# A change to a kernel

A Trainium2 kernel in raw Bass. Each change is traced through the code before it is run; then its result is given, and at the end why.

## The inputs

From the reference program:

~~~python
kernel_name = 'mk_flamingo_gated_d1_seqx_r4_6d3a7f'
~~~

The reference program's inputs, by name, type and shape:

~~~text
x: float32 [16, 128, 256]
ctx_1024: float32 [16, 128, 256]
g_xattn: float32 [1]
g_ffn: float32 [1]
L0_xattn_Wq: float32 [256, 256]
L0_xattn_Wk: float32 [256, 256]
L0_xattn_Wv: float32 [256, 256]
L0_xattn_Wo: float32 [256, 256]
L0_ffn_w1: float32 [1024, 256]
L0_ffn_conv_w: float32 [1024, 1, 3]
L0_ffn_conv_b: float32 [1024]
L0_ffn_w2: float32 [256, 1024]
~~~

## The kernel

This version passes the check below. Parts that the changes do not touch are left out, as marked.

~~~python
from contextlib import ExitStack
import concourse.bass as bass
from concourse import mybir
F32 = mybir.dt.float32
F32R = mybir.dt.float32r
BF16 = mybir.dt.bfloat16
ALU = mybir.AluOpType
ACT = mybir.ActivationFunctionType
AX = mybir.AxisListType
P = 128
NB = 16
D = 256
KD = D // P
NH = 16
DH = D // NH
HID = 1024
NC_ = HID // P
NG = 4
GH = NH // NG
ROW = P // NG
VW = DH + 1
AVW = P
SB = 4
GT = SB * P
NGRP = NB // SB
F_LAG = SB + 2
F_STEP = NC_ // SB
EPS_LN = 1e-5
EPS_Q = 1e-5
QMAX = 127.0
WARM = 14
PIECES = 4
ROUND = 12582912.0
def wait(eng, sem, value):
    if isinstance(value, int) and value <= 0:
        return
    eng.wait_ge(sem, value)
def apart(eng, passed):
    eng.sem_inc(passed, 1)
def build(nc, x, ctxT, wqT, wkT, wvT, woT, w1T, w2T, cwb, gates, out):
    with ExitStack() as stack:
        def sb(name, shape, dt=F32):
            return stack.enter_context(nc.sbuf_tensor(name, shape, dt))
        def ps(name, cols):
            return stack.enter_context(nc.psum_tensor(name, [P, cols], F32))
        def sem(name):
            return stack.enter_context(nc.semaphore(name))
# ... lines 48 to 50 left out
        head_mask = sb("head_mask", [P, 2])
# ... lines 52 to 56 left out
        wq = sb("wq", [P, KD * D])
        wk = sb("wk", [P, KD * D])
        wv = sb("wv", [P, KD * D])
        wo = sb("wo", [P, KD * D])
        w1f = sb("w1f", [P, KD * HID])
        w2f = sb("w2f", [P, NC_ * D])
        w1q = sb("w1q", [P, KD * HID], BF16)
        w2q = sb("w2q", [P, NC_ * D], BF16)
# ... lines 65 to 72 left out
        cin = [sb(f"cin{i}", [P, KD * P]) for i in range(2)]
# ... lines 74 to 77 left out
        rstd1 = sb("rstd1", [P, 1])
        xn = [sb(f"xn{i}", [P, D]) for i in range(2)]
        xnT = sb("xnT", [P, KD * P])
        QT = [sb(f"QT{i}", [P, KD * P]) for i in range(2)]
        KT = [sb(f"KT{i}", [P, KD * 2 * P]) for i in range(2)]
        QTr = sb("QTr", [P, KD * P], F32R)
        KTr = sb("KTr", [P, KD * 2 * P], F32R)
        V = [sb(f"V{i}", [P, (NH - 1) * VW + AVW]) for i in range(2)]
        smax = sb("smax", [P, NH])
        negmax = sb("negmax", [P, P], BF16)
        maxT = [sb(f"maxT{i}", [P, P], BF16) for i in range(2)]
        prob = [sb(f"prob{g}", [P, GH * P]) for g in range(NG)]
        rden = sb("rden", [P, NH])
        att = sb("att", [P, D])
        attT = sb("attT", [P, KD * P])
        stats2 = sb("stats2", [P, 6])
        mv2 = sb("mv2", [P, 2])
        var2 = sb("var2", [P, 1])
        rstd2 = sb("rstd2", [P, 1])
# ... lines 97 to 101 left out
        deq = sb("deq", [P, NB * P])
        hid = [sb(f"hid{i}", [P, GT]) for i in range(2)]
        y = sb("y", [P, NGRP * NC_ * GT])
        z = [sb(f"z{i}", [P, HID]) for i in range(2)]
        zmax = [sb(f"zmax{i}", [P, 4]) for i in range(2)]
        zdeq = [sb(f"zdeq{i}", [P, 1]) for i in range(SB)]
        zq = [sb(f"zq{i}", [P, HID]) for i in range(2)]
        zqT = [sb(f"zqT{i}", [P, HID], BF16) for i in range(2)]
        ps_max2 = ps("ps_max2", 1024)
        ps_max = [ps_max2[:, 0:512], ps_max2[:, 512:1024]]
# ... lines 112 to 115 left out
        ps_k, ps_v = ps_proj[:, 0:256], ps_proj[:, 256:512]
        ps_xT, ps_q = ps_proj[:, 512:768], ps_proj[:, 768:1024]
        ps_maxT = ps_score[:, 0:P // 2].bitcast(BF16)
        shared = [ps_proj[:, 512:1024], ps_h[:, :]]
        ps_aT, ps_o = [b[:, 0:256] for b in shared], [b[:, 256:512] for b in shared]
# ... lines 121 to 129 left out
        c_in = [sem(f"c_in{i}") for i in range(2)]
        wk_in, wv_in, wq_in, wo_in = sem("wk_in"), sem("wv_in"), sem("wq_in"), sem("wo_in")
# ... lines 132 to 138 left out
            sem("st1_done"), sem("mv1_done"), sem("var1_done"), sem("rstd1_done"), sem("xn_done"))
        xT_ready, xT_done, kv_ready, k_done, v_done, q_ready, q_done = (
            sem("xT_ready"), sem("xT_done"), sem("kv_ready"), sem("k_done"), sem("v_done"), sem("q_ready"), sem("q_done"))
        kr_done, qr_done, max_ready, max_done, neg_hi, neg_done, mT_ready, mT_done = (
            sem("kr_done"), sem("qr_done"), sem("max_ready"), sem("max_done"), sem("neg_hi"),
            sem("neg_done"), sem("mT_ready"), sem("mT_done"))
        score_ready, exp_done, av_ready, rden_done, att_done, aT_ready, aT_done, o_ready = (
            sem("score_ready"), sem("exp_done"), sem("av_ready"), sem("rden_done"), sem("att_done"),
# ... lines 147 to 156 left out
        w1q_done, w2q_done, zqT_half = sem("w1q_done"), sem("w2q_done"), sem("zqT_half")
        gp_passed, dve_passed, act_passed = sem("gp_passed"), sem("dve_passed"), sem("act_passed")
        stored, const_ones, mask_done = sem("stored"), sem("const_ones"), sem("mask_done")
        block = stack.enter_context(nc.Block())
        def late_tiles(j, k):
            n = NC_ // SB
            first = 2 * n * (j - SB // 2) + n * k
            return range(first, first + n)
        def loads(b, p):
            return 8 * (b - p) + 16
        @block.sync
        def _(sp):
            def load_x(b, p):
                wait(sp, xn_done, b - 1)
                sp.dma_start(xin[p][:, :], x[bass.ds(b * P, P), :]).then_inc(x_in[p], 16)
            def load_c(b, p):
                wait(sp, kv_ready, b - 1)
                sp.dma_start(cin[p][:, :], ctxT[bass.ds(b * P, P), :]).then_inc(c_in[p], 16)
            tiled = "(k p) n -> p k n"
            def load_w(dst, src, k, done):
                sp.dma_start(dst[:, :].rearrange("p (k n) -> p k n", k=k), src.rearrange(tiled, p=P)).then_inc(done, 16)
            load_x(0, 0)
            load_c(0, 0)
            load_w(wk, wkT, KD, wk_in)
            load_w(wv, wvT, KD, wv_in)
            load_w(wq, wqT, KD, wq_in)
            load_x(1, 1)
            load_c(1, 1)
            sp.dma_start(gate_row[:, :], gates).then_inc(gate_in, 16)
            load_w(w1f, w1T, KD, w1_in)
            load_x(2, 0)
            load_w(w2f, w2T, NC_, w2_in)
            load_w(wo, woT, KD, wo_in)
            load_c(2, 0)
            load_x(3, 1)
            sp.dma_start(conv[:, :], cwb).then_inc(small_in, 16)
            sp.dma_start(xres[:, :].rearrange("p (b n) -> p b n", b=NB),
                         x.rearrange("(b p) n -> p b n", p=P)).then_inc(xres_in, 16)
            load_c(3, 1)
            with sp.Fori(4, NB - 1, 2) as i:
                for p in range(2):
                    load_x(i + p, p)
                    load_c(i + p, p)
            with sp.Fori(0, NB) as v:
                sp.wait_ge(res_done, v + 1)
                sp.dma_start(out[bass.ds(v * P, P), :], xres[:, bass.ds(v * D, D)]).then_inc(stored, 16)
            sp.wait_ge(stored, 16 * NB)
        @block.gpsimd
        def _(gp):
            gp.memset(ident[:, :], 0.0).then_inc(ident_zero, 1)
            gp.memset(minus_half[:, :], -0.5).then_inc(const_done, 1)
            gp.memset(minus_round[:, :], -ROUND).then_inc(const_done, 1)
            gp.memset(plus_round[:, :], ROUND).then_inc(const_done, 1)
            gp.wait_ge(ident_zero, 1)
            gp.affine_select(out=ident[:, :], in_=ident[:, :], compare_op=ALU.not_equal, fill=1.0, base=0,
                             pattern=[[-1, P]], channel_multiplier=1).then_inc(ident_done, 1)
            gp.wait_ge(const_done, 1)
            def inv_std(b, mv, var, rstd, mv_done, var_done, rstd_done):
                gp.wait_ge(mv_done, b + 1)
                apart(gp, gp_passed)
                gp.tensor_scalar(var[:, :], mv[:, 1:2], EPS_LN, None, ALU.add).then_inc(var_done, 1)
                gp.wait_ge(var_done, b + 1)
                gp.tensor_tensor(rstd[:, :], var[:, :], minus_half[:, :], ALU.pow).then_inc(rstd_done, 1)
            def inv_std1(b):
                inv_std(b, mv1, var1, rstd1, mv1_done, var1_done, rstd1_done)
            def inv_std2(b):
                inv_std(b, mv2, var2, rstd2, mv2_done, var2_done, rstd2_done)
            def round_qk(b, p):
                gp.wait_ge(k_done, b + 1)
                wait(gp, max_ready, NG * b)
                apart(gp, gp_passed)
                gp.tensor_copy(KTr[:, :], KT[p][:, :]).then_inc(kr_done, 1)
                gp.wait_ge(q_done, b + 1)
                apart(gp, gp_passed)
                gp.tensor_copy(QTr[:, :], QT[p][:, :]).then_inc(qr_done, 1)
            def step(b, p, a=True, ln=True, c=True):
                if ln:
                    inv_std1(b + 2)
                if a:
                    round_qk(b + 1, 1 - p)
                if c:
                    inv_std2(b - 1)
            inv_std1(0)
            inv_std1(1)
            step(0, 0, c=False)
            step(1, 1)
            with gp.Fori(2, NB - 3, 2) as i:
                step(i, 0)
                step(i + 1, 1)
            step(NB - 2, 0, ln=False)
            step(NB - 1, 1, a=False, ln=False)
            inv_std2(NB - 1)
        @block.tensor
        def _(pe):
            def x_transpose(b, p):
                pe.wait_ge(xn_done, b + 1)
                wait(pe, q_done, b)
                wait(pe, x1_done, b - 2)
                wait(pe, xq_done, b - 3)
                for t in range(KD):
                    mm = pe.transpose(ps_xT[:, t * P:(t + 1) * P], xn[p][:, t * P:(t + 1) * P], ident[:, :])
                mm.then_inc(xT_ready, 1)
            def project_k(b, p):
                pe.wait_ge(c_in[p], loads(b, p))
                wait(pe, v_done, b)
                for t in range(KD):
                    for k in range(KD):
                        pe.matmul(ps_k[:, t * P:(t + 1) * P], wk[:, k * D + t * P:k * D + (t + 1) * P],
                                  cin[p][:, k * P:(k + 1) * P], start=(k == 0), stop=(k == KD - 1))
            def project_v(b, p):
                for k in range(KD):
                    mm = pe.matmul(ps_v, cin[p][:, k * P:(k + 1) * P], wv[:, k * D:(k + 1) * D],
                                   start=(k == 0), stop=(k == KD - 1))
                mm.then_inc(kv_ready, 1)
            def project_q(b):
                pe.wait_ge(xT_done, b + 1)
                for t in range(KD):
                    for k in range(KD):
                        mm = pe.matmul(ps_q[:, t * P:(t + 1) * P], wq[:, k * D + t * P:k * D + (t + 1) * P],
                                       xnT[:, k * P:(k + 1) * P], start=(k == 0), stop=(k == KD - 1))
                mm.then_inc(q_ready, 1)
            def row_scores(b, g):
                pe.wait_ge(kr_done, b + 1)
                pe.wait_ge(qr_done, b + 1)
                wait(pe, max_done, NG * b + g - 1)
                rows = slice(g * ROW, (g + 1) * ROW)
                for t in range(KD):
                    mm = pe.matmul(ps_max[g % 2][:, t * 2 * P:(t + 1) * 2 * P], QTr[rows, t * P:(t + 1) * P],
                                   KTr[rows, t * 2 * P:(t + 1) * 2 * P], start=True, stop=True)
                mm.then_inc(max_ready, 1)
            def max_transpose(b):
                pe.wait_ge(neg_done, b + 1)
                wait(pe, exp_done, NG * b - 1)
                pe.transpose(ps_maxT, negmax[:, :], ident16[:, :]).then_inc(mT_ready, 1)
            def scores(b, p, g):
                pe.wait_ge(k_done, b + 1)
                pe.wait_ge(q_done, b + 1)
                pe.wait_ge(mT_done, b + 1)
                wait(pe, exp_done, NG * b + g - 1)
                rows = slice(g * ROW, (g + 1) * ROW)
                for j in range(GH):
                    t = j // 2
                    o = ps_score[:, (g % 2) * 512 + j * P:(g % 2) * 512 + (j + 1) * P]
                    pe.matmul(o, KT[p][rows, j * P:(j + 1) * P], QT[p][rows, t * P:(t + 1) * P],
                              start=True, stop=False)
                    mm = pe.matmul(o, pick_w[rows, j * P:(j + 1) * P], maxT[p][rows, :], start=False, stop=True)
                mm.then_inc(score_ready, 1)
            def weigh(b, p, g):
                pe.wait_ge(exp_done, NG * b + g + 1)
                if g == 0:
                    pe.wait_ge(v_done, b + 1)
                    wait(pe, att_done, b)
                for j in range(GH):
                    h = GH * g + j
                    mm = pe.matmul(ps_av[:, h * VW:h * VW + AVW], prob[g][:, j * P:(j + 1) * P],
                                   V[p][:, h * VW:h * VW + AVW], start=True, stop=True)
                mm.then_inc(av_ready, 1)
            def att_transpose(b, late=0):
                pe.wait_ge(att_done, b + 1)
                if late:
                    pe.wait_ge(hid_done, 1 + NC_ * (NGRP - 1))
                elif isinstance(b, int) and b + 3 > NB:
                    pe.wait_ge(xq_done, b - 1)
                else:
                    pe.wait_ge(q_done, b + 3)
                for t in range(KD):
                    mm = pe.transpose(ps_aT[late][:, t * P:(t + 1) * P], att[:, t * P:(t + 1) * P], ident[:, :])
                mm.then_inc(aT_ready, 1)
            def project_out(b, late=0):
                pe.wait_ge(aT_done, b + 1)
                for t in range(KD):
                    mm = pe.matmul(ps_o[late], attT[:, t * P:(t + 1) * P], wo[:, t * D:(t + 1) * D],
                                   start=(t == 0), stop=(t == KD - 1))
                mm.then_inc(o_ready, 1)
            def int_transpose(b, late=0):
                pe.wait_ge(diag_done, b + 1)
                pe.wait_ge(x1_done, min(b + 2, NB) if isinstance(b, int) else b + 2)
                if late:
                    wait(pe, xq_done, b)
                for k in range(KD):
                    pe.transpose(ps_xqT[late][:, k * P:(k + 1) * P], xq[:, k * P:(k + 1) * P], ident16[:, :])
                pe.matmul(ps_deq[late], ones[:, :], deq_diag[:, :], start=True, stop=True).then_inc(xq_ready, 1)
            def step(b, p, a=True, proj=True, c=True, d=True, extra=lambda k: None):
                n, np_ = b + 1, 1 - p
                if a and proj:
                    x_transpose(n, np_)
                    project_k(n, np_)
                max_transpose(b)
                if a and proj:
                    project_v(n, np_)
                    project_q(n)
                extra(0)
                scores(b, p, 0)
                if c:
                    att_transpose(b - 1)
                scores(b, p, 1)
                weigh(b, p, 0)
                if a:
                    row_scores(n, 0)
                if c:
                    project_out(b - 1)
                extra(1)
                scores(b, p, 2)
                weigh(b, p, 1)
                if a:
                    row_scores(n, 1)
                extra(2)
                scores(b, p, 3)
                if d:
                    int_transpose(b - 2)
                weigh(b, p, 2)
                if a:
                    row_scores(n, 2)
                extra(3)
                weigh(b, p, 3)
                if a:
                    row_scores(n, 3)
            def hidden(G, c):
                pe.wait_ge(hid_done, 1 + NC_ * G + c)
                pe.wait_ge(xq_done, SB * (G + 1))
                for k in range(KD):
                    mm = pe.matmul(ps_h[:, :], w1q[:, k * HID + c * P:k * HID + (c + 1) * P],
                                   xqT[:, bass.ds(k * NB * P + G * GT, GT)],
                                   start=(k == 0), stop=(k == KD - 1))
                mm.then_inc(h_ready, 1)
            def tiles(G, quarter, n=F_STEP):
                def place(k):
                    for i in range(n):
                        if i * SB // n == k:
                            hidden(G, n * quarter + i)
                return place
            pe.wait_ge(ident_done, 1)
            for i in range(WARM):
                pe.matmul(ps_av[:, 0:P], ident[:, :], ident[:, :], start=True, stop=True)
            x_transpose(0, 0)
            pe.wait_ge(wk_in, 16)
            project_k(0, 0)
            pe.wait_ge(wv_in, 16)
            project_v(0, 0)
            pe.wait_ge(wq_in, 16)
            project_q(0)
            project_k(1, 1)
            x_transpose(1, 1)
            row_scores(0, 0)
            project_v(1, 1)
            row_scores(0, 1)
            project_q(1)
            row_scores(0, 2)
            row_scores(0, 3)
            pe.wait_ge(gate_in, 16)
            pe.wait_ge(const_ones, 1)
            pe.wait_ge(v_done, 2)
            pe.matmul(ps_setup[:, 0:2], ones[0:1, :], gate_row[:, :], start=True, stop=True)
            pe.wait_ge(abs_done, 1)
            pe.matmul(ps_setup[:, 2:4], ones[:, :], abs_sum[:, :], start=True, stop=True).then_inc(sums_ready, 1)
            pe.wait_ge(ident16_done, 1)
            pe.wait_ge(pick_w_done, 1)
            pe.wait_ge(v_ones, 2)
            step(0, 0, proj=False, c=False, d=False)
            pe.wait_ge(wo_in, 16)
            pe.wait_ge(gate_done, 1)
            pe.wait_ge(mean_done, 1)
            step(1, 1, d=False)
            for b in range(2, F_LAG):
                step(b, b % 2)
            pe.wait_ge(w1q_done, PIECES)
            with pe.Fori(0, NGRP - 2) as G:
                for q in range(SB):
# ... lines 425 to 427 left out
            def z_transpose(G, j):
                pe.wait_ge(z_done, SB * G + j + 1)
                for c in range(NC_):
                    mm = pe.transpose(ps_z[j % 2][:, c * P:(c + 1) * P], z[j % 2][:, c * P:(c + 1) * P], ident[:, :])
                mm.then_inc(zT_ready, 1)
            def zq_transpose(G, j):
                pe.wait_ge(zq_done, SB * G + j + 1)
                for c in range(NC_):
                    mm = pe.transpose(ps_zq[:, c * P:(c + 1) * P], zq[j % 2][:, c * P:(c + 1) * P], ident[:, :])
                mm.then_inc(zqT_ready, 1)
            def project_down(v, j):
                wait(pe, res_done, v)
                pe.wait_ge(zqT_done, v + 1)
                pe.wait_ge(zqT_half, v + 1)
                for c in range(NC_):
                    mm = pe.matmul(ps_f, zqT[j % 2][:, c * P:(c + 1) * P], w2q[:, c * D:(c + 1) * D],
                                   start=(c == 0), stop=(c == NC_ - 1))
                mm.then_inc(f_ready, 1)
# ... lines 446 to 468 left out
            pe.wait_ge(xq_done, NB - 2)
            pe.wait_ge(w2q_done, PIECES)
            z_transpose(0, 0)
            slots(0, first=True, extra=last_work)
# ... lines 473 to 475 left out
            project_down(NB - 1, 1)
        @block.scalar
        def _(act):
            def x_copy(b):
                act.wait_ge(xT_ready, b + 1)
                act.activation(xnT[:, :], ps_xT, ACT.Copy).then_inc(xT_done, 1)
            def kv_copy(b, p):
                act.wait_ge(kv_ready, b + 1)
                wait(act, score_ready, NG * (b - 1))
                wait(act, kr_done, b - 1)
                for e in range(2):
                    ac = act.activation(KT[p][:, :].rearrange("p (t e k) -> p t e k", t=KD, e=2)[:, :, e, :],
                                        ps_k.rearrange("p (t k) -> p t k", t=KD), ACT.Copy,
                                        scale=head_mask[:, e:e + 1])
                ac.then_inc(k_done, 1)
                wait(act, av_ready, NG * (b - 1))
                act.activation(V[p][:, 0:NH * VW].rearrange("p (h w) -> p h w", w=VW)[:, :, 0:DH],
                               ps_v.rearrange("p (h w) -> p h w", w=DH), ACT.Copy).then_inc(v_done, 1)
            def q_copy(b, p):
                act.wait_ge(q_ready, b + 1)
                wait(act, qr_done, b - 1)
                act.activation(QT[p][:, :], ps_q, ACT.Copy).then_inc(q_done, 1)
            def max_copy(b, p):
                act.wait_ge(mT_ready, b + 1)
                act.activation(maxT[p][:, :], ps_maxT, ACT.Copy).then_inc(mT_done, 1)
            def exponent(b, g):
                act.wait_ge(score_ready, NG * b + g + 1)
                wait(act, av_ready, NG * (b - 1) + g + 1)
                act.activation(prob[g][:, :], ps_score[:, (g % 2) * 512:(g % 2 + 1) * 512], ACT.Exp,
                               scale=DH ** -0.5).then_inc(exp_done, 1)
            def att_copy(b, late=0):
                act.wait_ge(aT_ready, b + 1)
                wait(act, o_ready, b)
                act.activation(attT[:, :], ps_aT[late], ACT.Copy).then_inc(aT_done, 1)
            def step(b, p, a=True, proj=True, c=True, extra=lambda k: None):
                n, np_ = b + 1, 1 - p
                if a and proj:
                    x_copy(n)
                max_copy(b, p)
                if a and proj:
                    kv_copy(n, np_)
                    q_copy(n, np_)
                extra(0)
                exponent(b, 0)
                if c:
                    att_copy(b - 1)
                exponent(b, 1)
                extra(1)
                exponent(b, 2)
                extra(2)
                exponent(b, 3)
                extra(3)
                extra(4)
            def middle_tap(G, c):
                act.wait_ge(hid_done, NC_ * G + c + 2)
                apart(act, act_passed)
                act.activation(y[:, bass.ds((G * NC_ + c) * GT, GT)], hid[c % 2][:, :], ACT.Identity,
                               bias=conv[:, 4 * c + 3:4 * c + 4],
                               scale=conv[:, 4 * c + 1:4 * c + 2]).then_inc(tap1_done, 1)
            def tiles(G, quarter, n=F_STEP):
                def place(k):
                    for i in range(n):
                        if i * SB // n + 1 == k:
                            middle_tap(G, n * quarter + i)
                return place
            x_copy(0)
            act.wait_ge(mask_done, 1)
            act.wait_ge(v_ones, 2)
            kv_copy(0, 0)
            q_copy(0, 0)
            act.wait_ge(w1_in, 16)
            act.activation(y[:, 0:KD * HID], w1f[:, :], ACT.Abs, accum_out=abs_sum[:, 0:1])
            x_copy(1)
            kv_copy(1, 1)
            q_copy(1, 1)
            act.wait_ge(w2_in, 16)
            act.activation(y[:, KD * HID:2 * KD * HID], w2f[:, :], ACT.Abs,
                           accum_out=abs_sum[:, 1:2]).then_inc(abs_done, 1)
            act.wait_ge(sums_ready, 1)
            act.activation(gate[:, :], ps_setup[:, 0:2], ACT.Tanh).then_inc(gate_done, 1)
            step(0, 0, proj=False, c=False)
            step(1, 1)
# ... lines 558 to 561 left out
                for q in range(SB):
                    step(SB * G + F_LAG + q, q % 2, extra=tiles(G, q))
            for q in range(2):
                step(NB - 2 + q, q, a=(q == 0), extra=tiles(NGRP - 2, q, 2 * F_STEP))
            def silu(G, j):
                act.wait_ge(conv_done, NC_ * (G + 1) + 2)
                apart(act, act_passed)
                act.activation(z[j % 2][:, :].rearrange("p (c n) -> p c n", n=P),
                               y[:, bass.ds(G * NC_ * GT, NC_ * GT)].rearrange("p (c s n) -> p s c n", c=NC_, n=P)[:, j],
                               ACT.Silu).then_inc(z_done, 1)
            def quantise(G, j):
                act.wait_ge(zs_done, SB * G + j + 1)
                act.activation(zq[j % 2][:, :], ps_z[j % 2][:, :], ACT.Identity, bias=plus_round[:, :],
                               scale=zmax[j % 2][:, 2:3]).then_inc(zq_done, 1)
            def quantised_copy(G, j):
                act.wait_ge(zqT_ready, SB * G + j + 1)
                act.activation(zqT[j % 2][:, 0:HID // 2], ps_zq[:, 0:HID // 2], ACT.Identity,
                               bias=minus_round[:, :]).then_inc(zqT_done, 1)
            def slots(G, last=False, extra=lambda j, k: None):
                for j in range(SB):
                    extra(j, 0)
# ... lines 583 to 589 left out
            def last_work(j, k):
                if (j, k) == (0, 0):
                    att_copy(NB - 1, 1)
                if j > 1:
                    for c in late_tiles(j, k):
                        middle_tap(NGRP - 1, c)
            silu(0, 0)
            silu(0, 1)
            act.wait_ge(const_done, 3)
            slots(0, extra=last_work)
# ... lines 600 to 603 left out
        def _(dve):
            def at(b):
                return xres[:, bass.ds(b * D, D)]
            def norm_stats1(b, p):
                dve.wait_ge(x_in[p], loads(b, p))
                dve.bn_stats(stats1[:, :], xin[p][:, :]).then_inc(st1_done, 1)
                dve.wait_ge(st1_done, b + 1)
                apart(dve, dve_passed)
                dve.bn_aggr(mv1[:, :], stats1[:, :]).then_inc(mv1_done, 1)
            def norm1(b, p):
                dve.wait_ge(rstd1_done, b + 1)
                wait(dve, xT_ready, b - 1)
                dve.tensor_scalar(xn[p][:, :], xin[p][:, :], mv1[:, 0:1], rstd1[:, :],
                                  ALU.subtract, ALU.mult).then_inc(xn_done, 1)
            def row_max(b, g):
                dve.wait_ge(max_ready, NG * b + g + 1)
                dve.tensor_reduce(smax[:, g * GH:(g + 1) * GH],
                                  ps_max[g % 2].rearrange("p (j k) -> p j k", j=GH),
                                  AX.X, ALU.max).then_inc(max_done, 1)
# ... lines 623 to 631 left out
            def normalise(b):
                av = ps_av[:, 0:NH * VW].rearrange("p (h w) -> p h w", w=VW)
                dve.wait_ge(av_ready, NG * (b + 1))
                dve.reciprocal(rden[:, :].unsqueeze(2), av[:, :, DH:VW]).then_inc(rden_done, 1)
                dve.wait_ge(rden_done, b + 1)
                wait(dve, aT_ready, b)
                dve.tensor_tensor(att[:, :].rearrange("p (h w) -> p h w", w=DH), av[:, :, 0:DH],
                                  rden[:, :].unsqueeze(2).broadcast_to([P, NH, DH]), ALU.mult).then_inc(att_done, 1)
# ... lines 640 to 666 left out
            def int_copy(b, late=0):
                dve.wait_ge(xq_ready, b + 1)
                dve.tensor_copy(xqT[:, :].rearrange("p (k n) -> p k n", n=NB * P)[:, :, bass.ds(b * P, P)],
                                ps_xqT[late].rearrange("p (k n) -> p k n", n=P))
                dve.tensor_copy(deq[:, bass.ds(b * P, P)], ps_deq[late]).then_inc(xq_done, 1)
            def step(b, p, a=True, ln=True, c=True, d=True, extra=lambda k: None):
                n = b + 1
                if ln:
                    norm_stats1(b + 2, p)
                if d:
                    quantise1(b - 2)
                if ln:
                    norm1(b + 2, p)
                extra(0)
                if a:
                    row_max(n, 0)
                if c:
                    residual1(b - 1)
                extra(1)
                if a:
                    row_max(n, 1)
                extra(2)
                if d:
                    int_copy(b - 2)
                if a:
                    row_max(n, 2)
                extra(3)
                if a:
                    row_max(n, 3)
                    negate_max(n)
                normalise(b)
                extra(4)
            def dequantise(G, c):
                dve.wait_ge(h_ready, NC_ * G + c + 1)
                dve.wait_ge(conv_done, NC_ * G + c + 1)
                dve.tensor_tensor(hid[c % 2][:, :], ps_h[:, :], deq[:, bass.ds(G * GT, GT)],
                                  ALU.mult).then_inc(hid_done, 1)
# ... lines 704 to 714 left out
            def tiles(G, quarter, n=F_STEP):
                def place(k):
                    at_place = [i * SB // n for i in range(n)]
                    taps = [n * quarter + i for i in range(n) if min(at_place[i] + 2, SB) == k]
                    if taps:
                        outer_taps(G, taps)
                    for i in range(n):
                        if at_place[i] == k:
                            dequantise(G, n * quarter + i)
                return place
# ... lines 725 to 755 left out
            for j in range(GH):
                ins = dve.tensor_scalar(pick_w[:, j * P:(j + 1) * P], ones[:, :], pick[:, j:j + 1], None, ALU.mult)
            ins.then_inc(pick_w_done, 1)
            dve.wait_ge(k_done, 1)
            dve.tensor_copy(KTr[:, :], KT[0][:, :]).then_inc(kr_done, 1)
            dve.wait_ge(q_done, 1)
            dve.tensor_copy(QTr[:, :], QT[0][:, :]).then_inc(qr_done, 1)
            for g in range(NG):
                row_max(0, g)
            dve.wait_ge(negmax_zero, 1)
# ... lines 766 to 772 left out
            dve.reciprocal(w_scale[:, :], w_mean[:, :]).then_inc(scale_done, 1)
            dve.tensor_scalar(w_deq[:, 0:1], w_mean[:, 1:2], gate[:, 1:2], None, ALU.mult).then_inc(deq_done, 1)
            dve.wait_ge(xres_in, 16)
            step(1, 1, d=False)
# ... lines 777 to 797 left out
            def residual2(v, j):
                dve.wait_ge(f_ready, v + 1)
                dve.wait_ge(zdeq_done, v + 1)
                dve.scalar_tensor_tensor(at(v), ps_f, zdeq[j][:, :], at(v),
                                         ALU.mult, ALU.add).then_inc(res_done, 1)
            def quantised_copy(G, j):
                dve.wait_ge(zqT_ready, SB * G + j + 1)
                dve.tensor_scalar(zqT[j % 2][:, HID // 2:HID], ps_zq[:, HID // 2:HID], ROUND, None,
                                  ALU.subtract).then_inc(zqT_half, 1)
# ... lines 807 to 838 left out
def kernel(x, ctx_1024, g_xattn, g_ffn, L0_xattn_Wq, L0_xattn_Wk, L0_xattn_Wv, L0_xattn_Wo,
# ... lines 840 to 846 left out
    def heads(w):
        return np.asarray(w).reshape(KD, NG, 2, DH, D).transpose(1, 0, 2, 3, 4).reshape(D, D)
# ... lines 849 to 862 left out
    aps = [nc.dram_tensor(k, v.shape, F32, kind="ExternalInput").ap() for k, v in arrays.items()]
    out = nc.dram_tensor("out", (NB * P, D), F32, kind="ExternalOutput").ap()
# ... lines 865 to 868 left out
~~~

## The check

Each version is built for the chip and then run in the instruction-level simulator with its race detector on. The run must end, and the outputs must be finite and agree with the reference within bounds. A version can fail by a data race, a semaphore race, a deadlock, NaN or inf, wrong values, a read of memory that it has not written, or a refusal by the build. The simulator fills memory that was never written with NaN and refuses most reads of bytes that still belong to an earlier tile.

## Change 1, to the kernel above

~~~diff
--- before.py
+++ after.py
@@ -58,6 +58,11 @@
         wk = sb("wk", [P, KD * D])
         wv = sb("wv", [P, KD * D])
         wo = sb("wo", [P, KD * D])
+        def halves(name, cols, n=None):
+            if n:
+                return [halves(f"{name}{i}", cols) for i in range(n)]
+            return sb(name + "_hi", [P, cols], F32R), sb(name + "_lo", [P, cols], F32R)
+        wk2, wv2, wq2, wo2 = halves("wk", KD * D), halves("wv", KD * D), halves("wq", KD * D), halves("wo", KD * D)
         w1f = sb("w1f", [P, KD * HID])
         w2f = sb("w2f", [P, NC_ * D])
         w1q = sb("w1q", [P, KD * HID], BF16)
@@ -78,10 +83,12 @@
         rstd1 = sb("rstd1", [P, 1])
         xn = [sb(f"xn{i}", [P, D]) for i in range(2)]
         xnT = sb("xnT", [P, KD * P])
-        QT = [sb(f"QT{i}", [P, KD * P]) for i in range(2)]
-        KT = [sb(f"KT{i}", [P, KD * 2 * P]) for i in range(2)]
-        QTr = sb("QTr", [P, KD * P], F32R)
-        KTr = sb("KTr", [P, KD * 2 * P], F32R)
+        xnT2 = halves("xnT", KD * P)
+        cin2 = halves("cin", KD * P)
+        QT = sb("QT", [P, KD * P])
+        KT = sb("KT", [P, KD * 2 * P])
+        QT2 = halves("QT", KD * P, 2)
+        KT2 = halves("KT", KD * 2 * P, 2)
         V = [sb(f"V{i}", [P, (NH - 1) * VW + AVW]) for i in range(2)]
         smax = sb("smax", [P, NH])
         negmax = sb("negmax", [P, P], BF16)
@@ -90,6 +97,7 @@
         rden = sb("rden", [P, NH])
         att = sb("att", [P, D])
         attT = sb("attT", [P, KD * P])
+        attT2 = halves("attT", KD * P)
         stats2 = sb("stats2", [P, 6])
         mv2 = sb("mv2", [P, 2])
         var2 = sb("var2", [P, 1])
@@ -102,10 +110,10 @@
         deq = sb("deq", [P, NB * P])
         hid = [sb(f"hid{i}", [P, GT]) for i in range(2)]
         y = sb("y", [P, NGRP * NC_ * GT])
-        z = [sb(f"z{i}", [P, HID]) for i in range(2)]
+        z = [w1f[:, i * HID:(i + 1) * HID] for i in range(2)]
         zmax = [sb(f"zmax{i}", [P, 4]) for i in range(2)]
         zdeq = [sb(f"zdeq{i}", [P, 1]) for i in range(SB)]
-        zq = [sb(f"zq{i}", [P, HID]) for i in range(2)]
+        zq = [w2f[:, i * HID:(i + 1) * HID] for i in range(2)]
         zqT = [sb(f"zqT{i}", [P, HID], BF16) for i in range(2)]
         ps_max2 = ps("ps_max2", 1024)
         ps_max = [ps_max2[:, 0:512], ps_max2[:, 512:1024]]
@@ -139,8 +147,11 @@
             sem("st1_done"), sem("mv1_done"), sem("var1_done"), sem("rstd1_done"), sem("xn_done"))
         xT_ready, xT_done, kv_ready, k_done, v_done, q_ready, q_done = (
             sem("xT_ready"), sem("xT_done"), sem("kv_ready"), sem("k_done"), sem("v_done"), sem("q_ready"), sem("q_done"))
-        kr_done, qr_done, max_ready, max_done, neg_hi, neg_done, mT_ready, mT_done = (
-            sem("kr_done"), sem("qr_done"), sem("max_ready"), sem("max_done"), sem("neg_hi"),
+        k_hi, k_lo, q_hi, q_lo, x_lo, c_hi, c_lo, a_lo, w_hi, w_lo, wo_hi = (
+            sem("k_hi"), sem("k_lo"), sem("q_hi"), sem("q_lo"), sem("x_lo"), sem("c_hi"), sem("c_lo"),
+            sem("a_lo"), sem("w_hi"), sem("w_lo"), sem("wo_hi"))
+        max_ready, max_done, neg_hi, neg_done, mT_ready, mT_done = (
+            sem("max_ready"), sem("max_done"), sem("neg_hi"),
             sem("neg_done"), sem("mT_ready"), sem("mT_done"))
         score_ready, exp_done, av_ready, rden_done, att_done, aT_ready, aT_done, o_ready = (
             sem("score_ready"), sem("exp_done"), sem("av_ready"), sem("rden_done"), sem("att_done"),
@@ -170,7 +181,10 @@
                 wait(sp, xn_done, b - 1)
                 sp.dma_start(xin[p][:, :], x[bass.ds(b * P, P), :]).then_inc(x_in[p], 16)
             def load_c(b, p):
-                wait(sp, kv_ready, b - 1)
+                if isinstance(b, int) and b < 4:
+                    wait(sp, kv_ready, b - 1)
+                else:
+                    sp.wait_ge(c_lo, b - 3)
                 sp.dma_start(cin[p][:, :], ctxT[bass.ds(b * P, P), :]).then_inc(c_in[p], 16)
             tiled = "(k p) n -> p k n"
             def load_w(dst, src, k, done):
@@ -221,24 +235,33 @@
                 inv_std(b, mv1, var1, rstd1, mv1_done, var1_done, rstd1_done)
             def inv_std2(b):
                 inv_std(b, mv2, var2, rstd2, mv2_done, var2_done, rstd2_done)
-            def round_qk(b, p):
-                gp.wait_ge(k_done, b + 1)
-                wait(gp, max_ready, NG * b)
-                apart(gp, gp_passed)
-                gp.tensor_copy(KTr[:, :], KT[p][:, :]).then_inc(kr_done, 1)
-                gp.wait_ge(q_done, b + 1)
-                apart(gp, gp_passed)
-                gp.tensor_copy(QTr[:, :], QT[p][:, :]).then_inc(qr_done, 1)
-            def step(b, p, a=True, ln=True, c=True):
+            def rest(value, parts, value_done, count, done):
+                gp.wait_ge(value_done, count)
+                gp.tensor_tensor(parts[1][:, :], value[:, :], parts[0][:, :], ALU.subtract).then_inc(done, 1)
+            def step(b, p, a=True, proj=True, ln=True, c=True):
+                n, np_ = b + 1, 1 - p
+                if a and proj:
+                    rest(xnT, xnT2, xT_done, n + 1, x_lo)
                 if ln:
                     inv_std1(b + 2)
-                if a:
-                    round_qk(b + 1, 1 - p)
+                if a and proj:
+                    rest(KT, KT2[np_], k_done, n + 1, k_lo)
+                    rest(QT, QT2[np_], q_done, n + 1, q_lo)
+                if c:
+                    rest(attT, attT2, aT_done, b, a_lo)
+                if ln:
+                    rest(cin[p], cin2, c_hi, b + 1, c_lo)
                 if c:
                     inv_std2(b - 1)
             inv_std1(0)
             inv_std1(1)
-            step(0, 0, c=False)
+            for b in range(2):
+                rest(KT, KT2[b], k_done, b + 1, k_lo)
+                rest(QT, QT2[b], q_done, b + 1, q_lo)
+            for value, parts in ((wk, wk2), (wv, wv2), (wq, wq2)):
+                rest(value, parts, w_hi, 1, w_lo)
+            rest(wo, wo2, wo_hi, 1, w_lo)
+            step(0, 0, proj=False, c=False)
             step(1, 1)
             with gp.Fori(2, NB - 3, 2) as i:
                 step(i, 0)
@@ -248,6 +271,14 @@
             inv_std2(NB - 1)
         @block.tensor
         def _(pe):
+            def product(out, stationary, moving):
+                parts = [(0, 0), (1, 0), (0, 1)] if len(moving[0]) == 2 else [(0, 0)]
+                terms = [(s[i], m[j]) for i, j in parts for s, m in zip(stationary, moving)]
+                for n, (s, m) in enumerate(terms):
+                    mm = pe.matmul(out, s, m, start=(n == 0), stop=(n == len(terms) - 1))
+                return mm
+            def cut(parts, first, n):
+                return [part[:, first:first + n] for part in parts]
             def x_transpose(b, p):
                 pe.wait_ge(xn_done, b + 1)
                 wait(pe, q_done, b)
@@ -256,49 +287,44 @@
                 for t in range(KD):
                     mm = pe.transpose(ps_xT[:, t * P:(t + 1) * P], xn[p][:, t * P:(t + 1) * P], ident[:, :])
                 mm.then_inc(xT_ready, 1)
-            def project_k(b, p):
-                pe.wait_ge(c_in[p], loads(b, p))
+            def project_k(b, w, c):
                 wait(pe, v_done, b)
                 for t in range(KD):
-                    for k in range(KD):
-                        pe.matmul(ps_k[:, t * P:(t + 1) * P], wk[:, k * D + t * P:k * D + (t + 1) * P],
-                                  cin[p][:, k * P:(k + 1) * P], start=(k == 0), stop=(k == KD - 1))
-            def project_v(b, p):
-                for k in range(KD):
-                    mm = pe.matmul(ps_v, cin[p][:, k * P:(k + 1) * P], wv[:, k * D:(k + 1) * D],
-                                   start=(k == 0), stop=(k == KD - 1))
-                mm.then_inc(kv_ready, 1)
-            def project_q(b):
-                pe.wait_ge(xT_done, b + 1)
+                    product(ps_k[:, t * P:(t + 1) * P], [cut(w, k * D + t * P, P) for k in range(KD)],
+                            [cut(c, k * P, P) for k in range(KD)])
+            def project_v(b, w, c):
+                product(ps_v, [cut(c, k * P, P) for k in range(KD)],
+                        [cut(w, k * D, D) for k in range(KD)]).then_inc(kv_ready, 1)
+            def project_q(b, w, xT):
                 for t in range(KD):
-                    for k in range(KD):
-                        mm = pe.matmul(ps_q[:, t * P:(t + 1) * P], wq[:, k * D + t * P:k * D + (t + 1) * P],
-                                       xnT[:, k * P:(k + 1) * P], start=(k == 0), stop=(k == KD - 1))
+                    mm = product(ps_q[:, t * P:(t + 1) * P], [cut(w, k * D + t * P, P) for k in range(KD)],
+                                 [cut(xT, k * P, P) for k in range(KD)])
                 mm.then_inc(q_ready, 1)
-            def row_scores(b, g):
-                pe.wait_ge(kr_done, b + 1)
-                pe.wait_ge(qr_done, b + 1)
+            def row_scores(b, p, g):
+                pe.wait_ge(k_hi, b + 1)
+                pe.wait_ge(q_hi, b + 1)
                 wait(pe, max_done, NG * b + g - 1)
                 rows = slice(g * ROW, (g + 1) * ROW)
                 for t in range(KD):
-                    mm = pe.matmul(ps_max[g % 2][:, t * 2 * P:(t + 1) * 2 * P], QTr[rows, t * P:(t + 1) * P],
-                                   KTr[rows, t * 2 * P:(t + 1) * 2 * P], start=True, stop=True)
+                    mm = pe.matmul(ps_max[g % 2][:, t * 2 * P:(t + 1) * 2 * P], QT2[p][0][rows, t * P:(t + 1) * P],
+                                   KT2[p][0][rows, t * 2 * P:(t + 1) * 2 * P], start=True, stop=True)
                 mm.then_inc(max_ready, 1)
             def max_transpose(b):
                 pe.wait_ge(neg_done, b + 1)
                 wait(pe, exp_done, NG * b - 1)
                 pe.transpose(ps_maxT, negmax[:, :], ident16[:, :]).then_inc(mT_ready, 1)
             def scores(b, p, g):
-                pe.wait_ge(k_done, b + 1)
-                pe.wait_ge(q_done, b + 1)
+                pe.wait_ge(k_lo, b + 1)
+                pe.wait_ge(q_lo, b + 1)
                 pe.wait_ge(mT_done, b + 1)
                 wait(pe, exp_done, NG * b + g - 1)
                 rows = slice(g * ROW, (g + 1) * ROW)
                 for j in range(GH):
                     t = j // 2
                     o = ps_score[:, (g % 2) * 512 + j * P:(g % 2) * 512 + (j + 1) * P]
-                    pe.matmul(o, KT[p][rows, j * P:(j + 1) * P], QT[p][rows, t * P:(t + 1) * P],
-                              start=True, stop=False)
+                    for n, (hk, hq) in enumerate([(0, 0), (1, 0), (0, 1)]):
+                        pe.matmul(o, KT2[p][hk][rows, j * P:(j + 1) * P], QT2[p][hq][rows, t * P:(t + 1) * P],
+                                  start=(n == 0), stop=False)
                     mm = pe.matmul(o, pick_w[rows, j * P:(j + 1) * P], maxT[p][rows, :], start=False, stop=True)
                 mm.then_inc(score_ready, 1)
             def weigh(b, p, g):
@@ -323,11 +349,9 @@
                     mm = pe.transpose(ps_aT[late][:, t * P:(t + 1) * P], att[:, t * P:(t + 1) * P], ident[:, :])
                 mm.then_inc(aT_ready, 1)
             def project_out(b, late=0):
-                pe.wait_ge(aT_done, b + 1)
-                for t in range(KD):
-                    mm = pe.matmul(ps_o[late], attT[:, t * P:(t + 1) * P], wo[:, t * D:(t + 1) * D],
-                                   start=(t == 0), stop=(t == KD - 1))
-                mm.then_inc(o_ready, 1)
+                pe.wait_ge(a_lo, b + 1)
+                product(ps_o[late], [cut(attT2, t * P, P) for t in range(KD)],
+                        [cut(wo2, t * D, D) for t in range(KD)]).then_inc(o_ready, 1)
             def int_transpose(b, late=0):
                 pe.wait_ge(diag_done, b + 1)
                 pe.wait_ge(x1_done, min(b + 2, NB) if isinstance(b, int) else b + 2)
@@ -340,37 +364,39 @@
                 n, np_ = b + 1, 1 - p
                 if a and proj:
                     x_transpose(n, np_)
-                    project_k(n, np_)
+                    pe.wait_ge(c_lo, n - 1)
+                    project_k(n, wk2, cin2)
+                    project_v(n, wv2, cin2)
                 max_transpose(b)
+                extra(0)
                 if a and proj:
-                    project_v(n, np_)
-                    project_q(n)
-                extra(0)
+                    pe.wait_ge(x_lo, n - 1)
+                    project_q(n, wq2, xnT2)
                 scores(b, p, 0)
+                scores(b, p, 1)
+                weigh(b, p, 0)
                 if c:
                     att_transpose(b - 1)
-                scores(b, p, 1)
-                weigh(b, p, 0)
                 if a:
-                    row_scores(n, 0)
+                    row_scores(n, np_, 0)
+                scores(b, p, 2)
+                extra(1)
+                weigh(b, p, 1)
                 if c:
                     project_out(b - 1)
-                extra(1)
-                scores(b, p, 2)
-                weigh(b, p, 1)
                 if a:
-                    row_scores(n, 1)
+                    row_scores(n, np_, 1)
                 extra(2)
                 scores(b, p, 3)
                 if d:
                     int_transpose(b - 2)
                 weigh(b, p, 2)
                 if a:
-                    row_scores(n, 2)
+                    row_scores(n, np_, 2)
                 extra(3)
                 weigh(b, p, 3)
                 if a:
-                    row_scores(n, 3)
+                    row_scores(n, np_, 3)
             def hidden(G, c):
                 pe.wait_ge(hid_done, 1 + NC_ * G + c)
                 pe.wait_ge(xq_done, SB * (G + 1))
@@ -390,19 +416,23 @@
                 pe.matmul(ps_av[:, 0:P], ident[:, :], ident[:, :], start=True, stop=True)
             x_transpose(0, 0)
             pe.wait_ge(wk_in, 16)
-            project_k(0, 0)
+            pe.wait_ge(c_in[0], loads(0, 0))
+            project_k(0, [wk], [cin[0]])
             pe.wait_ge(wv_in, 16)
-            project_v(0, 0)
+            project_v(0, [wv], [cin[0]])
             pe.wait_ge(wq_in, 16)
-            project_q(0)
-            project_k(1, 1)
+            pe.wait_ge(xT_done, 1)
+            project_q(0, [wq], [xnT])
+            pe.wait_ge(c_in[1], loads(1, 1))
+            project_k(1, [wk], [cin[1]])
             x_transpose(1, 1)
-            row_scores(0, 0)
-            project_v(1, 1)
-            row_scores(0, 1)
-            project_q(1)
-            row_scores(0, 2)
-            row_scores(0, 3)
+            row_scores(0, 0, 0)
+            project_v(1, [wv], [cin[1]])
+            row_scores(0, 0, 1)
+            pe.wait_ge(xT_done, 2)
+            project_q(1, [wq], [xnT])
+            row_scores(0, 0, 2)
+            row_scores(0, 0, 3)
             pe.wait_ge(gate_in, 16)
             pe.wait_ge(const_ones, 1)
             pe.wait_ge(v_done, 2)
@@ -413,7 +443,7 @@
             pe.wait_ge(pick_w_done, 1)
             pe.wait_ge(v_ones, 2)
             step(0, 0, proj=False, c=False, d=False)
-            pe.wait_ge(wo_in, 16)
+            pe.wait_ge(w_lo, 4)
             pe.wait_ge(gate_done, 1)
             pe.wait_ge(mean_done, 1)
             step(1, 1, d=False)
@@ -476,25 +506,34 @@
             project_down(NB - 1, 1)
         @block.scalar
         def _(act):
-            def x_copy(b):
+            def x_copy(b, split=True):
                 act.wait_ge(xT_ready, b + 1)
+                if split:
+                    act.activation(xnT2[0][:, :], ps_xT, ACT.Copy)
                 act.activation(xnT[:, :], ps_xT, ACT.Copy).then_inc(xT_done, 1)
-            def kv_copy(b, p):
+            def context_high(b, p):
+                act.wait_ge(c_in[p], loads(b, p))
+                act.wait_ge(kv_ready, b)
+                act.activation(cin2[0][:, :], cin[p][:, :], ACT.Copy).then_inc(c_hi, 1)
+            def k_copy(b, p):
                 act.wait_ge(kv_ready, b + 1)
                 wait(act, score_ready, NG * (b - 1))
-                wait(act, kr_done, b - 1)
-                for e in range(2):
-                    ac = act.activation(KT[p][:, :].rearrange("p (t e k) -> p t e k", t=KD, e=2)[:, :, e, :],
-                                        ps_k.rearrange("p (t k) -> p t k", t=KD), ACT.Copy,
-                                        scale=head_mask[:, e:e + 1])
-                ac.then_inc(k_done, 1)
+                wait(act, k_lo, b)
+                for dst, done in ((KT2[p][0], k_hi), (KT, k_done)):
+                    for e in range(2):
+                        ac = act.activation(dst[:, :].rearrange("p (t e k) -> p t e k", t=KD, e=2)[:, :, e, :],
+                                            ps_k.rearrange("p (t k) -> p t k", t=KD), ACT.Copy,
+                                            scale=head_mask[:, e:e + 1])
+                    ac.then_inc(done, 1)
+            def v_copy(b, p):
                 wait(act, av_ready, NG * (b - 1))
                 act.activation(V[p][:, 0:NH * VW].rearrange("p (h w) -> p h w", w=VW)[:, :, 0:DH],
                                ps_v.rearrange("p (h w) -> p h w", w=DH), ACT.Copy).then_inc(v_done, 1)
             def q_copy(b, p):
                 act.wait_ge(q_ready, b + 1)
-                wait(act, qr_done, b - 1)
-                act.activation(QT[p][:, :], ps_q, ACT.Copy).then_inc(q_done, 1)
+                wait(act, q_lo, b)
+                act.activation(QT2[p][0][:, :], ps_q, ACT.Copy).then_inc(q_hi, 1)
+                act.activation(QT[:, :], ps_q, ACT.Copy).then_inc(q_done, 1)
             def max_copy(b, p):
                 act.wait_ge(mT_ready, b + 1)
                 act.activation(maxT[p][:, :], ps_maxT, ACT.Copy).then_inc(mT_done, 1)
@@ -506,22 +545,27 @@
             def att_copy(b, late=0):
                 act.wait_ge(aT_ready, b + 1)
                 wait(act, o_ready, b)
+                act.activation(attT2[0][:, :], ps_aT[late], ACT.Copy)
                 act.activation(attT[:, :], ps_aT[late], ACT.Copy).then_inc(aT_done, 1)
-            def step(b, p, a=True, proj=True, c=True, extra=lambda k: None):
+            def step(b, p, a=True, proj=True, ln=True, c=True, extra=lambda k: None):
                 n, np_ = b + 1, 1 - p
                 if a and proj:
                     x_copy(n)
+                    k_copy(n, np_)
                 max_copy(b, p)
                 if a and proj:
-                    kv_copy(n, np_)
                     q_copy(n, np_)
                 extra(0)
                 exponent(b, 0)
+                if a and proj:
+                    v_copy(n, np_)
+                exponent(b, 1)
                 if c:
                     att_copy(b - 1)
-                exponent(b, 1)
                 extra(1)
                 exponent(b, 2)
+                if ln:
+                    context_high(b + 2, p)
                 extra(2)
                 exponent(b, 3)
                 extra(3)
@@ -538,19 +582,26 @@
                         if i * SB // n + 1 == k:
                             middle_tap(G, n * quarter + i)
                 return place
-            x_copy(0)
+            x_copy(0, split=False)
             act.wait_ge(mask_done, 1)
             act.wait_ge(v_ones, 2)
-            kv_copy(0, 0)
+            k_copy(0, 0)
+            v_copy(0, 0)
             q_copy(0, 0)
+            x_copy(1, split=False)
+            k_copy(1, 1)
+            v_copy(1, 1)
+            q_copy(1, 1)
             act.wait_ge(w1_in, 16)
             act.activation(y[:, 0:KD * HID], w1f[:, :], ACT.Abs, accum_out=abs_sum[:, 0:1])
-            x_copy(1)
-            kv_copy(1, 1)
-            q_copy(1, 1)
+            for value, parts in ((wk, wk2), (wv, wv2), (wq, wq2)):
+                ac = act.activation(parts[0][:, :], value[:, :], ACT.Copy)
+            ac.then_inc(w_hi, 1)
             act.wait_ge(w2_in, 16)
             act.activation(y[:, KD * HID:2 * KD * HID], w2f[:, :], ACT.Abs,
                            accum_out=abs_sum[:, 1:2]).then_inc(abs_done, 1)
+            act.wait_ge(wo_in, 16)
+            act.activation(wo2[0][:, :], wo[:, :], ACT.Copy).then_inc(wo_hi, 1)
             act.wait_ge(sums_ready, 1)
             act.activation(gate[:, :], ps_setup[:, 0:2], ACT.Tanh).then_inc(gate_done, 1)
             step(0, 0, proj=False, c=False)
@@ -562,7 +613,7 @@
                 for q in range(SB):
                     step(SB * G + F_LAG + q, q % 2, extra=tiles(G, q))
             for q in range(2):
-                step(NB - 2 + q, q, a=(q == 0), extra=tiles(NGRP - 2, q, 2 * F_STEP))
+                step(NB - 2 + q, q, a=(q == 0), ln=False, extra=tiles(NGRP - 2, q, 2 * F_STEP))
             def silu(G, j):
                 act.wait_ge(conv_done, NC_ * (G + 1) + 2)
                 apart(act, act_passed)
@@ -593,6 +644,8 @@
                 if j > 1:
                     for c in late_tiles(j, k):
                         middle_tap(NGRP - 1, c)
+            act.wait_ge(w1q_done, PIECES)
+            act.wait_ge(w2q_done, PIECES)
             silu(0, 0)
             silu(0, 1)
             act.wait_ge(const_done, 3)
@@ -756,10 +809,6 @@
             for j in range(GH):
                 ins = dve.tensor_scalar(pick_w[:, j * P:(j + 1) * P], ones[:, :], pick[:, j:j + 1], None, ALU.mult)
             ins.then_inc(pick_w_done, 1)
-            dve.wait_ge(k_done, 1)
-            dve.tensor_copy(KTr[:, :], KT[0][:, :]).then_inc(kr_done, 1)
-            dve.wait_ge(q_done, 1)
-            dve.tensor_copy(QTr[:, :], QT[0][:, :]).then_inc(qr_done, 1)
             for g in range(NG):
                 row_max(0, g)
             dve.wait_ge(negmax_zero, 1)
~~~

### Trace

1. The diff in order.
   - Allocations: F32R pairs `wk2, wv2, wq2, wo2, xnT2, cin2, attT2`, and double-slot `QT2`, `KT2`. `QT` and `KT` become single. `QTr` and `KTr` go. `z` and `zq` become views of `w1f` and `w2f`.
   - Semaphores: `kr_done`, `qr_done` go; `k_hi, k_lo, q_hi, q_lo, x_lo, c_hi, c_lo, a_lo, w_hi, w_lo, wo_hi` arrive.
   - SP: `load_c` waits on `c_lo` from block 4.
   - GpSimd: `round_qk` becomes `rest`, which writes low parts.
   - PE: `product`, `cut`, three-term products, new waits, reordered `step`, new preamble.
   - ACT: split copies, `context_high`, new order, weight high parts, waits before `silu`.
   - DVE: the `KTr`/`QTr` copies go.

2. Space. Halves of four weights add 16 KiB, `xnT2`, `cin2`, `attT2` add 6, `QT2` 4, `KT2` 8. Removed are 1+2 (second `QT`, `KT`), 1+2 (`QTr`, `KTr`) and 16 (`z`, `zq`). Net growth is 12 KiB. The printed or inferable large buffers come to about 194 KiB, `y` being 64 of them. The Trainium skill's SBUF page gives about 208 KiB usable. The unseen rest is small tiles, so no overflow is shown.

3. Operands. GpSimd `tensor_tensor` in `rest` reads only SBUF. ACT reads PSUM and writes SBUF. `product` with `[wk], [cin[0]]` gives one-element cuts, so only term (0,0). With pairs it gives hi·hi, lo·hi, hi·lo: six matmuls at KD = 2, with start on n = 0 and stop on n = 5. Missing lo·lo is tiny. `scores` has three terms, then `pick_w` with stop. These are legal as printed.

4. Are the weights' high parts read from landed DMAs? ACT reads `wk`, `wv`, `wq` after `q_copy(1)`, whose `q_ready` follows the PE waits on `wk_in`, `wv_in`, `wq_in`. `wo` has its own `act.wait_ge(wo_in, 16)`. GpSimd increments `w_lo` four times and PE waits for 4. This closes.

5. x path, n = 2. `x_copy(2)` writes `xnT2[0]`, then `xnT` with `xT_done` = 3. `rest(xnT, xnT2, xT_done, 3, x_lo)` makes `x_lo` = 1, and PE waits `x_lo >= n - 1` = 1. Reuse at n = 3: `x_transpose(3)` waits `q_done` 3, which follows `q_ready` 3, after `project_q(2)` and its `x_lo` wait. The overwrite is ordered.

6. K and Q. Preamble: `rest` gives `k_lo` = 1 and 2. `k_copy(1, 1)` waits `k_lo` 1, so the single `KT` is free. GpSimd reaches it after `inv_std1(0)` and `inv_std1(1)`, which ask only for DVE statistics. For n = 9, `wait(act, score_ready, 32)` covers `scores(7)`, the last reader of `KT2[1]`, and `k_lo` 9 covers GpSimd's reading of block 8. `scores` waits `k_lo`, `q_lo` at b + 1. Ordered likewise for Q.

7. Context. ACT `context_high(b + 2)` runs in steps 0 to 13 (`ln=False` in the last two). It waits for the load and `kv_ready` b + 2, so `project_v(b + 1)` has finished with `cin2`. GpSimd makes `c_lo` = 1 for block 2, and PE `step(1)` waits `c_lo` 1. `load_c(4)` waits `c_lo` 1: block 2 in `cin[0]` has been read. At block 15, PE needs 14; GpSimd steps 0..13 give 14. Consistent.

8. PSUM banks after the reorder. `project_k` and `project_v` write the first `ps_proj` bank after `v_done` n. `max_transpose` writes a `ps_score` bank while ACT reads `ps_proj`. `att_transpose(b - 1)` enters the second `ps_proj` bank after `q_done` b + 2, thus after `q_copy(n)`. `project_out` waits `a_lo`, which implies `aT_done`. `x_transpose(n + 1)` waits `x1_done` and `xq_done`. No bank meeting appears in the printed lines.

9. Do the aliases collide? `z` spans 2·1024 columns of `w1f`'s 2048, and `zq` the same in `w2f`. Before `silu(0, 0)` ACT waits `w1q_done` and `w2q_done` for `PIECES`. The `Abs` reads are earlier on ACT itself, and the same waits cover them. The quantising lines are left out; the full piece counts cover the printed relation.

10. Attention output, first trips. `att_copy(0)` in `step(1)` makes `aT_done` = 1. GpSimd `step(1)` with c runs `rest(attT, attT2, aT_done, b, a_lo)` with b = 1, making `a_lo` = 1. `project_out(0)` waits `a_lo >= 1`. Overwrite of `attT` by `att_copy(1)` waits `o_ready` 1, which is behind `a_lo` 1. Good. Middle: step 8 gives `a_lo` = 8 for `project_out(7)`, which asks for 8.

11. Does the count reach the last block? `a_lo` is incremented only inside GpSimd `step` under `if c`. `step(0, ...)` has `c=False`. The others are `step(1, 1)`, the loop `gp.Fori(2, NB - 3, 2)` covering steps 2 to 13, `step(NB - 2, ...)` and `step(NB - 1, 1, a=False, ln=False)`. That is 15 increments, for blocks 0 to 14. After the last step GpSimd has only `inv_std2(NB - 1)`; no `rest` on `attT` for block 15 exists.

12. Who asks for 16? ACT's printed `last_work` does `att_copy(NB - 1, 1)` at (0, 0), raising `aT_done` to 16. The matching PE consumer is `project_out(b, late)`, whose `late=1` form uses `ps_o[late]`. The PE `last_work` body is left out, and the diff does not alter it. Yet `project_out(NB - 1, 1)` is needed: PE steps project out only b - 1 ≤ 14, and `int_transpose` has `x1_done` waits of `min(b + 2, NB)` = 16. Formerly it waited `aT_done` 16, which ACT supplies. Now it waits `pe.wait_ge(a_lo, 16)` against a maximum of 15.

13. Can anything else raise `a_lo`? No other printed line names it, and unseen unchanged lines predate it. PE stops there. GpSimd's final `inv_std2(15)` waits `mv2_done` 16, which needs block 15's residual and thus `o_ready` 16. SP waits for `res_done`, which never comes. This holds on every schedule.

14. Weighing. Steps 2 to 10 show the splits, slots and banks ordered up to the tail, so no earlier fault is expected. The missing low part for the last attention block leaves the semaphore one short. The forecast is a hang at the late `project_out`. The remaining doubt is in the left-out lines only.

Verdict before the run: it deadlocks (chance of passing: 4 in 100).

### Result

The version deadlocked.

~~~text
DeadlockException: Deadlock detected!
simulate(): machine quiescent with 43 timeline(s) still parked — deadlock:
  core 0 I-2597: parked on SemWait { wait: SyncWait { sync_type: semaphore, id: 149, ant_name: Some("a_lo"), wait_mode: sem_ge_imm, wait_value: Some(16), wait_reg: None }, receive_overhead_ns: 29 }
  core 0 I-2616: parked on DeviceAcqu
~~~

## Trying a fix

Steps 11 to 13 found it: the message's wait for `a_lo` at 16 is the late `project_out(NB - 1, 1)`, while the GpSimd steps raise `a_lo` only to 15. A sixteenth `rest` on `attT` must precede `inv_std2(NB - 1)`, which itself needs that output. The message is cut after I-2616.

~~~diff
--- before.py
+++ after.py
@@ -269,4 +269,5 @@
             step(NB - 2, 0, ln=False)
             step(NB - 1, 1, a=False, ln=False)
+            rest(attT, attT2, aT_done, NB, a_lo)
             inv_std2(NB - 1)
         @block.tensor
~~~

The added `rest` waits for `aT_done` 16 from the late `att_copy` and raises `a_lo` to 16. That copy waits for `o_ready` 15, so the previous product has finished with `attT2`. `rest` stands ahead of `inv_std2(NB - 1)`, so no wait circle forms, and no buffer is added. What remains open is the tail: the reuse of `w1f` and `w2f` as `z` and `zq`, and its left-out lines. A pass is likely. Chance of passing: 87 in 100.

The patched version passed the check.

The pass confirms that the sixteenth `rest` closes the fault, and that the tail behind it, with `z` and `zq` on `w1f` and `w2f`, holds in the simulator; the patched version was not run on a chip. The patch cures the fault: it writes block 15's low part as well as raising the count. It gives up no part of the change. The cause inferred the late PE call and the need of `inv_std2(NB - 1)` for its output from left-out lines.

## Why change 1 failed

The deciding rule comes from the code: a wait for a count that a single producer raises by one each time is met only if that producer runs that many times, the tail's block included. Before the change `project_out` waited on `aT_done`, which ACT's `att_copy(NB - 1, 1)` raises for block 15 too, and that protected the same tail. A chip would hang too; the Trainium skill's page on debugging hangs lists unsatisfiable semaphore waits as a cause. That hang was not run.

The trace in hindsight. The forecast was right, and for the right cause. Step 11, which counts the increments of `a_lo`, decides the case and holds, as do steps 12 and 13, which match them to the late wait. Recounted: net growth of 12 KiB, six matmuls per full `product`, and 14 increments of `c_lo` against the 14 asked for block 15. Steps 12 and 13 rested on the left-out PE `last_work` and the left-out producers of `mv2_done`; the message settles that a wait on `a_lo` for block 15 exists and starves. Step 9 rested on left-out quantising lines and step 2 on unseen small tiles. The patched version's pass settles both for the simulator.

To carry over. When a wait is moved to a new semaphore whose producer sits in a pipelined `step`, count its increments through the epilogue as well. A last block that the steps do not serve needs its own producer call, placed in its engine's program ahead of any instruction there that waits for what the consumer yields.
